# A change to a kernel

A Trainium2 kernel in raw Bass. Each change is traced through the code before it is run; then its result is given, and at the end why.

## The inputs

From the reference program:

~~~python
kernel_name = 'mk_seq_preln_d1_jaxref_r4_61c83c'
_drawn_inputs = setup_inputs
def setup_inputs(seed: int=0):
    np.random.seed(seed)
    _w = jnp.asarray
    def _L0_attn_setup():
        import jax, jax.numpy as jnp
        import numpy as np
        D_MODEL = 256
        N_HEADS = 16
        D_HEAD = D_MODEL // N_HEADS
        B, T = (2, 512)
        EPS = 1e-05
        key = jax.random.key(seed)
        ks = jax.random.split(key, 5)
        s = 1.0 / np.sqrt(D_MODEL)
        return {'x': jax.random.normal(ks[0], (B, T, D_MODEL), dtype=jnp.float32), 'W_q': jax.random.normal(ks[1], (D_MODEL, D_MODEL), dtype=jnp.float32) * s, 'W_k': jax.random.normal(ks[2], (D_MODEL, D_MODEL), dtype=jnp.float32) * s, 'W_v': jax.random.normal(ks[3], (D_MODEL, D_MODEL), dtype=jnp.float32) * s, 'W_o': jax.random.normal(ks[4], (D_MODEL, D_MODEL), dtype=jnp.float32) * s, 'gn_weight': jnp.ones((D_MODEL,), dtype=jnp.float32), 'gn_bias': jnp.zeros((D_MODEL,), dtype=jnp.float32)}
    _L0_attn_in = _L0_attn_setup()
    def _L0_ffn_setup():
        import jax, jax.numpy as jnp
        import numpy as np
        E = 8
        TOPK = 2
        PRIME = 11
        HASH_OFF = 7919
        N_SHARED = 1
        key = jax.random.key(seed)
        ks = jax.random.split(key, 8)
        B, T, C, Hs, Hr = (4, 2048, 256, 512, 256)
        sc = lambda k, shape, fan: jax.random.normal(k, shape, jnp.float32) * fan ** (-0.5)
        return {'x': jax.random.normal(ks[0], (B, T, C), jnp.float32), 't_emb': jax.random.normal(ks[1], (B, C), jnp.float32), 'sw1': sc(ks[2], (C, Hs), C), 'sb1': jnp.zeros((Hs,), jnp.float32), 'sw3': sc(ks[3], (C, Hs), C), 'sb3': jnp.zeros((Hs,), jnp.float32), 'sw2': sc(ks[4], (Hs, C), Hs), 'sb2': jnp.zeros((C,), jnp.float32), 'w1': sc(ks[5], (E, C, Hr), C), 'b1': jnp.zeros((E, Hr), jnp.float32), 'w2': sc(ks[6], (E, Hr, C), Hr), 'b2': jnp.zeros((E, C), jnp.float32)}
    _L0_ffn_in = _L0_ffn_setup()
    _d = {'L0_attn_x': _L0_attn_in['x'], 'L0_attn_W_q': _L0_attn_in['W_q'], 'L0_attn_W_k': _L0_attn_in['W_k'], 'L0_attn_W_v': _L0_attn_in['W_v'], 'L0_attn_W_o': _L0_attn_in['W_o'], 'L0_attn_gn_weight': _L0_attn_in['gn_weight'], 'L0_attn_gn_bias': _L0_attn_in['gn_bias'], 'L0_ffn_t_emb': _L0_ffn_in['t_emb'], 'L0_ffn_sw1': _L0_ffn_in['sw1'], 'L0_ffn_sb1': _L0_ffn_in['sb1'], 'L0_ffn_sw3': _L0_ffn_in['sw3'], 'L0_ffn_sb3': _L0_ffn_in['sb3'], 'L0_ffn_sw2': _L0_ffn_in['sw2'], 'L0_ffn_sb2': _L0_ffn_in['sb2'], 'L0_ffn_w1': _L0_ffn_in['w1'], 'L0_ffn_b1': _L0_ffn_in['b1'], 'L0_ffn_w2': _L0_ffn_in['w2'], 'L0_ffn_b2': _L0_ffn_in['b2']}
    _x0 = _d['L0_attn_x']
    _d['L0_attn_x'] = jax.random.normal(jax.random.fold_in(jax.random.key(seed), 1), (4, 1024, 256), dtype=_x0.dtype)
    del _x0
    return _d
def setup_inputs(seed=0):
    import zlib
    import numpy as np
    out = dict(_drawn_inputs(seed))
    spreads = {'L0_attn_gn_weight': (1.0, 0.2),
     'L0_attn_gn_bias': (0.0, 0.1),
     'L0_ffn_sb1': (0.0, 0.375),
     'L0_ffn_sb3': (0.0, 0.393),
     'L0_ffn_sb2': (0.0, 0.1),
     'L0_ffn_b1': (0.0, 0.503),
     'L0_ffn_b2': (0.0, 0.341)}
    factors = {}
    for name, (base, spread) in spreads.items():
        noise = np.random.default_rng([zlib.crc32(name.encode()), seed]).standard_normal(out[name].shape)
        drawn = base * np.exp(spread * noise) if base else spread * noise
        out[name] = jnp.asarray(drawn.astype(out[name].dtype))
    for name, factor in factors.items():
        out[name] = (out[name] * factor).astype(out[name].dtype)
    return out
~~~

## The kernel

This version passes the check below. Parts that the changes do not touch are left out, as marked.

~~~python
from contextlib import ExitStack
import concourse.bass as bass
from concourse import mybir
F32 = mybir.dt.float32
F32R = mybir.dt.float32r
ALU = mybir.AluOpType
ACT = mybir.ActivationFunctionType
P = 128
NBATCH, T, D = 4, 1024, 256
CB = D // P
NH, DH = 16, 16
EPS = 1e-5
SUPER = 256
NSUP = T // SUPER
TILES = SUPER // P
CH = 64
CPS = SUPER // CH
CPB = T // CH
GROUPS = NH * DH // P
PAIRS = 4
NE = 8
HS, HR = 512, 256
MS, MR = HS // P, HR // P
HALF = T // 2
ORDER = [NE - 1] + list(range(NE - 1))
MASK_COLS = dict(ident=(0, P), blockmask=(P, 2 * P), headmean=(2 * P, 3 * P), causal=(3 * P, 3 * P + CH),
                  parity=(3 * P + CH, 3 * P + CH + 2))
MASK_W = 3 * P + CH + 2
class SplitWeight:
    def __init__(self, nc, ctx, name, shape, lo_first=False):
        if not lo_first:
            self.hi = ctx.enter_context(nc.sbuf_tensor(name + "_hi", shape, F32R))
        with nc.sbuf_tensor(name + "_raw", shape, F32) as self.raw:
            pass
        self.lo = ctx.enter_context(nc.sbuf_tensor(name + "_lo", shape, F32R))
        if lo_first:
            self.hi = ctx.enter_context(nc.sbuf_tensor(name + "_hi", shape, F32R))
    def flat(self, part, first=0, end=None):
        a = part[:, first:end]
        return a.rearrange("p a b -> p (a b)") if len(a.shape) == 3 else a.rearrange("p a b c -> p (a b c)")
def ahead(b, s, k):
    return b + (s + k) // NSUP, (s + k) % NSUP
def moe_retention(nc, xa, xs, wattn, gnw, gnb, sw1, sw3, sw2, w1, w2, sb1, sb3, b1, sb2, b2, decay, masks, out):
    x1_dram = nc.dram_tensor("x1_scratch", [NBATCH, P, NE * D], F32).ap()
    last = NBATCH - 1
    with ExitStack() as ctx:
        def sem(name):
            return ctx.enter_context(nc.semaphore(name))
        banks = [ctx.enter_context(nc.psum_tensor(f"bank{i}", [P, 512], F32)) for i in range(8)]
        p_bank, s_bank, y_bank = banks[0:2], banks[2], banks[3:5]
        a_bank, b_bank, c_bank = banks[5:8]
        last_out_bank = (c_bank, y_bank[0], y_bank[1], s_bank)
        h1_bank, h3_bank = (a_bank, p_bank[0]), (b_bank, p_bank[1])
        t2_bank = (a_bank, b_bank, p_bank[0], p_bank[1])
        e_bank, o_bank = y_bank, (s_bank, c_bank)
        def sb(name, shape, dt=F32, stack=ctx):
            return stack.enter_context(nc.sbuf_tensor(name, shape, dt))
        sw1_split = SplitWeight(nc, ctx, "sw1", [P, CB, HS])
        sw3_split = SplitWeight(nc, ctx, "sw3", [P, CB, HS])
        wo_split = SplitWeight(nc, ctx, "wo", [P, 1, CB, D])
        msk = sb("msk", [P, MASK_W])
# ... lines 62 to 84 left out
        hf = [xres[:, MR * i:MR * (i + 1), :] for i in range(2)]
        with ExitStack() as phase1:
            def sb1_(name, shape, dt=F32):
                return sb(name, shape, dt, phase1)
# ... lines 89 to 118 left out
        sw2_split = SplitWeight(nc, ctx, "sw2", [P, MS, D])
        w2_split = SplitWeight(nc, ctx, "w2", [P, NE, MR, D])
        ghi = [sb("ghi0", [P, MS, HALF], F32R), ghi1]
        glo = [sb("glo0", [P, MS, HALF], F32R), glo1]
        sil = [sb(f"sil{i}", [P, HALF]) for i in range(2)]
        gf = [sb("gf0", [P, HALF]), sb("gf1", [P, HALF]), gf2]
        def const(name):
            return msk[:, slice(*MASK_COLS[name])]
        def expert_buffer(e):
            return 3 if e == NE - 1 else e % 3
        ident, blockmask, headmean, causal, parity = (const(n) for n in ("ident", "blockmask", "headmean", "causal", "parity"))
        wo_hi, wo_lo = wo_split.hi[:, 0], wo_split.lo[:, 0]
        x_landed = [sem(f"x_landed{i}") for i in range(NSUP)]
        w_landed = [sem(f"w{n}_landed") for n in "qkvo"]
        dec0_landed, dec_landed, msk_landed, gn_landed = (sem(n) for n in ("dec0_landed", "dec_landed", "msk_landed", "gn_landed"))
# ... lines 134 to 137 left out
        t_done, xhi_ready, xlo_ready = sem("t_done"), sem("xhi_ready"), sem("xlo_ready")
        q_done, k_done, v_done, kt_done = (sem(n) for n in ("q_done", "k_done", "v_done", "kt_done"))
        keo_ready, y0_moved = sem("keo_ready"), sem("y0_moved")
        sw13_landed, sw13_hi, sw13_lo = sem("sw13_landed"), sem("sw13_hi"), sem("sw13_lo")
        qT_ready, kT_ready, v_copied, ktok_copied, qexp_ready = (
            sem(n) for n in ("qT_ready", "kT_ready", "v_copied", "ktok_copied", "qexp_ready"))
# ... lines 144 to 154 left out
        sw2_landed, sw2_hi, w2_hi, w2_lo = sem("sw2_landed"), sem("sw2_hi"), sem("w2_hi"), sem("w2_lo")
# ... lines 156 to 159 left out
        h1_done, h3_done, sil_ready, gf_ready, ghi_ready, glo_ready = (
            sem(n) for n in ("h1_done", "h3_done", "sil_ready", "gf_ready", "ghi_ready", "glo_ready"))
        e_done, gelu_ready, ehi_ready, elo_ready, slot_done, biased, o_ready = (
            sem(n) for n in ("e_done", "gelu_ready", "ehi_ready", "elo_ready", "slot_done", "biased", "o_ready"))
        block = ctx.enter_context(nc.Block())
        @block.sync
        def _(sp):
            sp.dma_start(xin[0][:], xa[0]).then_inc(x_landed[0], 16)
            sp.dma_start(msk[:], masks).then_inc(msk_landed, 16)
            for i in range(3):
                sp.dma_start(wqkv_split.raw[:, i], wattn[:, i]).then_inc(w_landed[i], 16)
            sp.dma_start(xin[1][:], xa[1]).then_inc(x_landed[1], 16)
            sp.dma_start(dec[:, :, :, 0:SUPER], decay[:, :, :, 0:SUPER]).then_inc(dec0_landed, 16)
            for s in range(2, NSUP):
                sp.dma_start(xin[s][:], xa[s]).then_inc(x_landed[s], 16)
            sp.dma_start(dec[:, :, :, SUPER:T], decay[:, :, :, SUPER:T]).then_inc(dec_landed, 16)
            sp.dma_start(gn_w[:], gnw).then_inc(gn_landed, 16)
            sp.dma_start(gn_b[:], gnb).then_inc(gn_landed, 16)
            sp.dma_start(wo_split.raw[:, 0], wattn[:, 3]).then_inc(w_landed[3], 16)
            sp.dma_start(sw1_split.raw[:], sw1).then_inc(sw13_landed, 16)
            sp.dma_start(sw3_split.raw[:], sw3).then_inc(sw13_landed, 16)
            sp.dma_start(xres[:], xs[0]).then_inc(xres_landed, 16)
            for dst, src in ((s1b, sb1), (s3b, sb3), (r1b, b1)):
# ... lines 183 to 213 left out
            sp.wait_ge(kT_ready, NBATCH * NSUP)
            sp.dma_start(w1_split.raw[:], w1).then_inc(w1_landed, 16)
            next_xres(last)
            sp.wait_ge(y_done, NBATCH * CPB)
            sp.dma_start(sw2_split.raw[:], sw2).then_inc(sw2_landed, 16)
            sp.dma_start(w2_split.raw[:], w2).then_inc(w2_landed, 16)
            store_x1(last)
            sp.wait_ge(x1_stored, NBATCH * 16)
# ... lines 222 to 228 left out
        def _(pe):
            def split_product(o, w, x, first=True, last=True):
                n = len(w)
                for c in range(n):
                    for j, (l, r) in enumerate(((0, 0), (1, 0), (0, 1))):
                        mm = nc.tensor.matmul(o, w[c][l], x[c][r], start=first and c == 0 and j == 0,
                                              stop=last and c == n - 1 and j == 2)
                return mm
            def transpose_x(b, s):
                h = b * NSUP + s
                pe.wait_ge(xn_ready, h + 1)
                if not (isinstance(h, int) and h == 0):
                    pe.wait_ge(v_copied, h)
                for c in range(CB):
                    for t in range(TILES):
                        mm = nc.tensor.transpose(a_bank[:, c * SUPER + t * P:c * SUPER + (t + 1) * P],
                                                 xin[s][:, t, c * P:(c + 1) * P], ident)
                mm.then_inc(t_done, 1)
            def project(b, s):
                h = b * NSUP + s
                static0 = isinstance(h, int) and h == 0
                x = [(xhi[:, c, :], xlo[:, c, :]) for c in range(CB)]
                pe.wait_ge(xlo_ready, h + 1)
                for i, (bank, done) in enumerate(((b_bank, q_done), (c_bank, k_done))):
                    if static0:
                        pe.wait_ge(wlo_ready, i + 1)
                    elif i == 0:
                        pe.wait_ge(ktok_copied, h)
                    else:
                        pe.wait_ge(kT_ready, h)
                        if s == 2 and not (isinstance(b, int) and b == 0):
                            pe.wait_ge(gn_ve, b)
                    for g in range(GROUPS):
                        w = [(wqkv_split.hi[:, i, c, g * P:(g + 1) * P], wqkv_split.lo[:, i, c, g * P:(g + 1) * P]) for c in range(CB)]
                        mm = split_product(bank[:, g * SUPER:(g + 1) * SUPER], w, x)
                    mm.then_inc(done, 1)
                if static0:
                    pe.wait_ge(wlo_ready, 3)
                for t in range(TILES):
                    w = [(xhi[:, c, t * P:(t + 1) * P], xlo[:, c, t * P:(t + 1) * P]) for c in range(CB)]
                    mm = split_product(a_bank[:, t * D:(t + 1) * D], w, [(wqkv_split.hi[:, 2, c, :], wqkv_split.lo[:, 2, c, :]) for c in range(CB)])
                mm.then_inc(v_done, 1)
            def k_by_tokens(b, s):
                h = b * NSUP + s
                pe.wait_ge(kT_ready, h + 1)
                pe.wait_ge(qT_ready, h + 1)
                for t in range(TILES):
                    for g in range(GROUPS):
                        o = (t * GROUPS + g) * P
                        mm = nc.tensor.transpose(b_bank[:, o:o + P], kT[s % 2][:, g, t * P:(t + 1) * P], ident)
                mm.then_inc(kt_done, 1)
            def scores(b, s, c):
                n = (b * NSUP + s) * CPS + c
# ... lines 282 to 286 left out
                for g in range(GROUPS):
                    mm = nc.tensor.matmul(p_bank[c % 2][:, g * PAIRS * CH:(g + 1) * PAIRS * CH],
                                          keo[s % 2][:, c, g, :, :], qexp[s % 2][:, c, g, :, :], start=True, stop=True)
                mm.then_inc(sc_done, 1)
            def retain(b, s, c):
                n = (b * NSUP + s) * CPS + c
# ... lines 293 to 327 left out
            def output(b, j, bank):
# ... lines 329 to 332 left out
                for i in range(2):
                    at = (2 * j + i) * P
                    w = [(yhi[:, c, at:at + P], ylo[:, c, at:at + P]) for c in range(CB)]
                    mm = split_product(bank[:, i * D:(i + 1) * D], w, [(wo_hi[:, c, :], wo_lo[:, c, :]) for c in range(CB)])
                mm.then_inc(o_done, 1)
            def step(b, s, norm=False, out=False):
                static = isinstance(b, int)
                g = b * NSUP + s
                more = [not (static and g + k >= NBATCH * NSUP) for k in range(3)]
                if more[1]:
                    project(*ahead(b, s, 1))
                for c in range(CPS):
                    if c == 0:
                        scores(b, s, 0)
                    if c + 1 < CPS:
                        scores(b, s, c + 1)
                    elif more[1]:
                        k_by_tokens(*ahead(b, s, 1))
                    if out and c == CPS - 1:
                        output(b - 1, c, c_bank)
                    retain(b, s, c)
                    if c == 0 and more[2]:
                        transpose_x(*ahead(b, s, 2))
                    if c == 0 and not more[1]:
                        transpose_x2(0, 0)
                    if norm and c == 1:
                        head_means(b - 1)
                    if norm and c == 2:
                        head_vars(b - 1)
                    if out and c < CPS - 1:
                        output(b - 1, c, c_bank)
                if out:
                    pe.wait_ge(x1_ready, b * 4)
            def transpose_x2(b, half):
                if not (isinstance(b, int) and b == 0) and half == 0:
                    pe.wait_ge(sil_ready, b * 8)
                    pe.wait_ge(gf_ready, b * 8)
                pe.wait_ge(xn2_ready, b * 2 + (half + 1))
                for c in range(CB):
                    for t in range(4):
                        mm = nc.tensor.transpose(t2_bank[2 * half + c][:, t * P:(t + 1) * P],
                                                 xl[:, 4 * half + t, c * P:(c + 1) * P], ident)
                    mm.then_inc(t2_done, 1)
            def shared(b, i):
                half, m = i // MS, i % MS
# ... lines 378 to 382 left out
                for w13, bank, done, read in ((sw1_split, h1_bank, h1_done, sil_ready), (sw3_split, h3_bank, h3_done, gf_ready)):
                    if i >= 2:
                        pe.wait_ge(read, b * 8 + (i - 1))
                    w = [(w13.hi[:, c, m * P:(m + 1) * P], w13.lo[:, c, m * P:(m + 1) * P]) for c in range(CB)]
                    split_product(bank[m % 2][:], w, x).then_inc(done, 1)
            def expert(b, q):
                e = ORDER[q]
                if q >= 2:
                    pe.wait_ge(gelu_ready, b * NE + (q - 1))
                x = [(x2hi[:, c, e * P:(e + 2) * P], x2lo[:, c, e * P:(e + 2) * P]) for c in range(CB)]
                for m in range(MR):
                    w = [(w1_split.hi[:, e, c, m * P:(m + 1) * P], w1_split.lo[:, e, c, m * P:(m + 1) * P]) for c in range(CB)]
                    mm = split_product(e_bank[q % 2][:, m * 2 * P:(m + 1) * 2 * P], w, x)
                mm.then_inc(e_done, 1)
            def slot(b, s):
                if s in (0, 4):
                    pe.wait_ge(glo_ready, b * 8 + (s + 4))
                if s >= 2:
                    pe.wait_ge(o_ready, b * NE + (s - 1))
                half, at = s // 4, slice(s % 4 * P, (s % 4 + 1) * P)
                g = [(ghi[half][:, m, at], glo[half][:, m, at]) for m in range(MS)]
                w = [(sw2_split.hi[:, m, :], sw2_split.lo[:, m, :]) for m in range(MS)]
                if s == 0:
                    pe.wait_ge(elo_ready, b * NE + 2)
                elif s < NE - 1:
                    pe.wait_ge(elo_ready, b * NE + (s + 2))
                for e, part in (((s - 1) % NE, 1), (s, 0)):
                    k = expert_buffer(e)
                    g += [(ehi[k][:, m, part * P:(part + 1) * P], elo[k][:, m, part * P:(part + 1) * P]) for m in range(MR)]
                    w += [(w2_split.hi[:, e, m, :], w2_split.lo[:, e, m, :]) for m in range(MR)]
                split_product(o_bank[s % 2][:, 0:D], g, w).then_inc(slot_done, 1)
            def experts(b, more):
                expert(b, 0)
                expert(b, 1)
                for q in range(2, NE):
                    expert(b, q)
                    slot(b, q - 2)
                if more:
                    transpose_x2(b + 1, 0)
                    transpose_x2(b + 1, 1)
                slot(b, NE - 2)
                slot(b, NE - 1)
            pe.wait_ge(msk_landed, 16)
            transpose_x(0, 0)
            project(0, 0)
            transpose_x(0, 1)
            k_by_tokens(0, 0)
            step(0, 0)
            step(0, 1)
            with pe.Fori(0, NBATCH - 1) as b:
                step(b, 2)
                step(b, 3)
# ... lines 435 to 457 left out
            experts(last, False)
        @block.scalar
        def _(act):
            def high_x(b, s):
                h = b * NSUP + s
                act.wait_ge(t_done, h + 1)
                nc.scalar.activation(xhi[:].rearrange("p c t -> p (c t)"), a_bank[:], ACT.Copy).then_inc(xhi_ready, 1)
            def copy_v(b, s):
                h = b * NSUP + s
                act.wait_ge(v_done, h + 1)
                nc.scalar.activation(vtok[s % 2][:].rearrange("p t g n -> p (t g n)"), a_bank[:], ACT.Copy)
                src = a_bank[:].rearrange("p (t r h e) -> p t r h e", t=TILES, h=2, e=DH)
                dst = vexp[s % 2][:].rearrange("p (t f) r (h e) -> p t f r h e", f=2, h=2)
                for f in range(2):
                    for h2 in range(2):
                        last = nc.scalar.activation(dst[64 * h2:64 * h2 + 64, :, f, :, h2, :],
                                                    src[64 * f:64 * f + 64, :, :, h2, :], ACT.Copy)
                last.then_inc(v_copied, 1)
            def copy_k(b, s):
                h = b * NSUP + s
                act.wait_ge(kt_done, h + 1)
                nc.scalar.activation(ktok[s % 2][:].rearrange("p t g n -> p (t g n)"), b_bank[:], ACT.Copy).then_inc(ktok_copied, 1)
            def spread_q(b, s, pairs):
                h = b * NSUP + s
                if 0 in pairs:
                    act.wait_ge(qT_ready, h + 1)
                for p in pairs:
                    at = slice(32 * p, 32 * p + 32)
                    cp = nc.scalar.activation(qexp[s % 2][at, :, :, p, :], qT[s % 2][at].rearrange("p g (c i) -> p c g i", c=CPS), ACT.Copy)
                if PAIRS - 1 in pairs:
                    cp.then_inc(qexp_ready, 1)
            def copy_y(b, s, c):
                n = (b * NSUP + s) * CPS + c
                act.wait_ge(y_done, n + 1)
                if s == 0 and c == 0 and not (isinstance(b, int) and b == 0):
                    act.wait_ge(y0_moved, b)
                dst = y0[:, :, c * CH:(c + 1) * CH] if s == 0 else yT[:, :, (s * CPS + c) * CH:(s * CPS + c + 1) * CH]
                nc.scalar.activation(dst,
# ... lines 496 to 507 left out
            def step(b, s, norm=False, out=False):
                static = isinstance(b, int)
                g = b * NSUP + s
                more = [not (static and g + k >= NBATCH * NSUP) for k in range(3)]
                if more[1]:
                    copy_v(*ahead(b, s, 1))
                copy_y(b, s, 0)
                if more[2]:
                    high_x(*ahead(b, s, 2))
                if not more[1]:
                    high_w1(0)
                    high_x2(0, 0)
                if more[1]:
                    spread_q(*ahead(b, s, 1), (0, 1))
                copy_y(b, s, 1)
                if more[1]:
                    spread_q(*ahead(b, s, 1), (2, 3))
                copy_y(b, s, 2)
                if more[1]:
                    copy_k(*ahead(b, s, 1))
                else:
                    high_w1(1)
                copy_y(b, s, 3)
                if norm:
                    normalise_y(b - 1)
                    for g in range(GROUPS):
                        high_y(b - 1, g)
            def high_w1(part):
                if part == 0:
                    act.wait_ge(w1_landed, 16)
                es = slice(part * NE // 2, (part + 1) * NE // 2)
                nc.scalar.activation(w1_split.hi[:, es], w1_split.raw[:, es], ACT.Copy).then_inc(w1_hi, 1)
            def high_w2(part):
                if part == 0:
                    act.wait_ge(w2_landed, 16)
                es = slice(part * NE // 2, (part + 1) * NE // 2)
                nc.scalar.activation(w2_split.hi[:, es], w2_split.raw[:, es], ACT.Copy, scale=0.25).then_inc(w2_hi, 1)
            def high_x2(b, half):
                for c in range(CB):
                    j = 2 * half + c
                    act.wait_ge(t2_done, b * 4 + (j + 1))
                    cp = nc.scalar.activation(x2hi[:, c, half * HALF:(half + 1) * HALF], t2_bank[j][:], ACT.Copy)
                    if half == 0:
                        cp = nc.scalar.activation(x2hi[:, c, T:T + P], t2_bank[j][:, 0:P], ACT.Copy)
                    cp.then_inc(x2hi_ready, 1)
            def silu(b, i):
                m = i % MS
                act.wait_ge(h1_done, b * 8 + (i + 1))
                if i >= 2:
                    act.wait_ge(gf_ready, b * 8 + (i - 1))
                nc.scalar.activation(sil[i % 2][:], h1_bank[i % 2][:], ACT.Silu, bias=s1b[:, m:m + 1]).then_inc(sil_ready, 1)
            def high_gate(b, i):
                act.wait_ge(gf_ready, b * 8 + (i + 1))
                nc.scalar.activation(ghi[i // MS][:, i % MS, :], gf[i % 3][:], ACT.Copy).then_inc(ghi_ready, 1)
            def experts(b, more):
                for q in range(NE):
                    e = ORDER[q]
                    act.wait_ge(e_done, b * NE + (q + 1))
                    if q >= 2:
                        act.wait_ge(elo_ready, b * NE + (q - 1))
                    for m in range(MR):
                        ge = nc.scalar.activation(hf[q % 2][:, m, :], e_bank[q % 2][:, m * 2 * P:(m + 1) * 2 * P], ACT.Gelu,
                                                  bias=r1b[:, e, m:m + 1])
                    ge.then_inc(gelu_ready, 1)
                    act.wait_ge(gelu_ready, b * NE + (q + 1))
                    nc.scalar.activation(ehi[expert_buffer(e)][:], hf[q % 2][:], ACT.Copy).then_inc(ehi_ready, 1)
                if more:
                    high_x2(b + 1, 0)
                    high_x2(b + 1, 1)
            high_x(0, 0)
            for i in range(3):
                act.wait_ge(w_landed[i], 16)
                nc.scalar.activation(wqkv_split.hi[:, i], wqkv_split.raw[:, i], ACT.Copy).then_inc(whi_ready, 1)
            act.wait_ge(cleared, 4)
            copy_v(0, 0)
            high_x(0, 1)
            spread_q(0, 0, range(PAIRS))
            copy_k(0, 0)
            act.wait_ge(w_landed[3], 16)
            nc.scalar.activation(wo_hi, wo_split.raw[:, 0], ACT.Copy).then_inc(whi_ready, 1)
            step(0, 0)
            act.wait_ge(sw13_landed, 32)
            for w in (sw1_split, sw3_split):
                nc.scalar.activation(w.hi[:], w.raw[:], ACT.Copy).then_inc(sw13_hi, 1)
            step(0, 1)
            with act.Fori(0, NBATCH - 1) as b:
# ... lines 594 to 604 left out
            high_y(last, 0)
            silu(0, 2)
            high_y(last, 1)
            high_gate(0, 1)
            silu(0, 3)
            high_gate(0, 2)
            silu(0, 4)
            high_gate(0, 3)
            act.wait_ge(sw2_landed, 16)
            nc.scalar.activation(sw2_split.hi[:], sw2_split.raw[:], ACT.Copy, scale=0.5).then_inc(sw2_hi, 1)
            silu(0, 5)
            high_gate(0, 4)
            high_w2(0)
            silu(0, 6)
            high_gate(0, 5)
            high_w2(1)
            silu(0, 7)
            high_gate(0, 6)
            high_gate(0, 7)
            act.wait_ge(x1_stored, NBATCH * 16)
            with act.Fori(0, last) as b:
                experts(b, True)
                for i in range(2 * MS):
                    silu(b + 1, i)
                    if i:
                        high_gate(b + 1, i - 1)
                high_gate(b + 1, 2 * MS - 1)
            experts(last, False)
        @block.vector
        def _(dve):
            def passed(s, value):
                dve.wait_ge(s, value)
                dve.sem_inc(dve_passed, 1)
            def ln_sums(b, s):
                h = b * NSUP + s
                dve.wait_ge(x_landed[s], (b + 1) * 16)
                for t in range(TILES):
                    st = nc.vector.bn_stats(ln_st[:, t, :], xin[s][:, t, :])
                st.then_inc(ln_stats, 1)
                passed(ln_stats, h + 1)
                for t in range(TILES):
                    ag = nc.vector.bn_aggr(ln_mv[:, t, :], ln_st[:, t, :])
                ag.then_inc(ln_aggr, 1)
                dve.wait_ge(ln_aggr, h + 1)
                nc.vector.tensor_scalar(ln_ve[:], ln_mv[:, :, 1], EPS, None, ALU.add).then_inc(ln_var, 1)
            def ln_apply(b, s):
                h = b * NSUP + s
                dve.wait_ge(ln_rstd, h + 1)
                for t in range(TILES):
                    ts = nc.vector.tensor_scalar(xin[s][:, t, :], xin[s][:, t, :], ln_mv[:, t, 0:1], ln_r[:, t:t + 1],
                                                 ALU.subtract, ALU.mult)
                ts.then_inc(xn_ready, 1)
            def spread_k(b, s, odd):
                h = b * NSUP + s
                if odd == 0:
                    dve.wait_ge(kT_ready, h + 1)
                k = kT[s % 2][:].rearrange("p g (c j) -> p c g j", c=CPS)
                ts = nc.vector.tensor_scalar(keo[s % 2][:, :, :, odd, :], k, parity[:, odd:odd + 1], None, ALU.mult)
                if odd:
                    ts.then_inc(keo_ready, 1)
            def low_x(b, s):
                h = b * NSUP + s
                dve.wait_ge(xhi_ready, h + 1)
                nc.vector.tensor_tensor(xlo[:].rearrange("p c t -> p (c t)"), a_bank[:],
                                        xhi[:].rearrange("p c t -> p (c t)").bitcast(F32), ALU.subtract).then_inc(xlo_ready, 1)
            def decay_qk(b, s, i):
                h = b * NSUP + s
                dst, bank, done, ready = ((qT, b_bank, q_done, qT_ready), (kT, c_bank, k_done, kT_ready))[i]
                dve.wait_ge(done, h + 1)
                nc.vector.tensor_tensor(dst[s % 2][:], bank[:].rearrange("p (g t) -> p g t", g=GROUPS),
                                        dec[:, i, :, s * SUPER:(s + 1) * SUPER], ALU.mult).then_inc(ready, 1)
            def mask_scores(b, s, c):
                n = (b * NSUP + s) * CPS + c
                dve.wait_ge(sc_done, n + 1)
                nc.vector.tensor_tensor(pm[c % 2][:], p_bank[c % 2][:].rearrange("p (a i) -> p a i", i=CH),
                                        causal.unsqueeze(1).broadcast_to([P, 2 * PAIRS, CH]), ALU.mult).then_inc(pm_ready, 1)
            def mask_state(b, s, c):
                m = s * CPS + c
# ... lines 683 to 718 left out
            def residual(b, j, bank):
                if j == 0:
                    dve.wait_ge(xres_landed, (b + 1) * 16)
                dve.wait_ge(o_done, b * 4 + (j + 1))
                part = xres[:, 2 * j:2 * j + 2, :].rearrange("p s d -> p (s d)")
                nc.vector.tensor_tensor(part, bank[:], part, ALU.add).then_inc(x1_ready, 1)
# ... lines 725 to 781 left out
            def ln2_sums(b, half):
                if half == 0:
                    dve.wait_ge(xl_landed, (b + 1) * 16)
                for t in range(4):
                    bs = nc.vector.bn_stats(ln2_st[:, t, :], xl[:, 4 * half + t, :])
                bs.then_inc(ln2_stats, 1)
                passed(ln2_stats, b * 2 + (half + 1))
                for t in range(4):
                    ag = nc.vector.bn_aggr(ln2_mv[:, t, :], ln2_st[:, t, :])
                ag.then_inc(ln2_aggr, 1)
                dve.wait_ge(ln2_aggr, b * 2 + (half + 1))
                nc.vector.tensor_scalar(ln2_ve[:], ln2_mv[:, :, 1], EPS, None, ALU.add).then_inc(ln2_var, 1)
# ... lines 794 to 799 left out
            def low_x2(b, half):
                for c in range(CB):
# ... lines 802 to 808 left out
                    tt.then_inc(x2lo_ready, 1)
            def gate(b, i):
                m = i % MS
                if i >= 3:
                    dve.wait_ge(glo_ready, b * 8 + (i - 2))
                dve.wait_ge(h3_done, b * 8 + (i + 1))
                dve.wait_ge(sil_ready, b * 8 + (i + 1))
                nc.vector.scalar_tensor_tensor(gf[i % 3][:], h3_bank[i % 2][:], s3b[:, m:m + 1], sil[i % 2][:],
                                               ALU.add, ALU.mult).then_inc(gf_ready, 1)
            def low_gate(b, i):
                half, m = i // MS, i % MS
                dve.wait_ge(ghi_ready, b * 8 + (i + 1))
                nc.vector.tensor_tensor(glo[half][:, m, :], gf[i % 3][:], ghi[half][:, m, :].bitcast(F32),
                                        ALU.subtract).then_inc(glo_ready, 1)
            def low_expert(b, q):
                k = expert_buffer(ORDER[q])
                dve.wait_ge(ehi_ready, b * NE + (q + 1))
                nc.vector.tensor_tensor(elo[k][:], hf[q % 2][:], ehi[k][:].bitcast(F32), ALU.subtract).then_inc(elo_ready, 1)
            def add_slot(b, s):
                if s == 0:
                    dve.wait_ge(biased, b + 1)
                dve.wait_ge(slot_done, b * NE + (s + 1))
                nc.vector.tensor_tensor(xr[:, s, :], o_bank[s % 2][:, 0:D], xr[:, s, :], ALU.add).then_inc(o_ready, 1)
            def experts(b, more):
                low_expert(b, 0)
                low_expert(b, 1)
                for q in range(2, NE):
                    if more and q in (2, 4):
                        ln2_sums(b + 1, q // 2 - 1)
                    low_expert(b, q)
                    if more and q in (2, 4):
                        ln2_apply(b + 1, q // 2 - 1)
                    add_slot(b, q - 2)
                if more:
                    low_x2(b + 1, 0)
                    low_x2(b + 1, 1)
                add_slot(b, NE - 2)
                add_slot(b, NE - 1)
            def low_w2(w, hi_done, scale, first, end):
                dve.wait_ge(*hi_done)
                nc.vector.scalar_tensor_tensor(w.flat(w.lo, first, end), w.flat(w.raw, first, end), scale,
                                               w.flat(w.hi, first, end).bitcast(F32), ALU.mult, ALU.subtract).then_inc(w2_lo, 1)
            for i in range(2):
                nc.vector.memset(vexp[i][:], 0.0).then_inc(cleared, 1)
            ln_sums(0, 0)
            ln_apply(0, 0)
            ln_sums(0, 1)
            ln_apply(0, 1)
            low_x(0, 0)
            def low_w(i):
                w, j = (wqkv_split, i) if i < 3 else (wo_split, 0)
                lo, raw, hi = w.lo[:, j], w.raw[:, j], w.hi[:, j]
                dve.wait_ge(whi_ready, i + 1)
                nc.vector.tensor_tensor(lo, raw, hi.bitcast(F32), ALU.subtract).then_inc(wlo_ready, 1)
            for i in range(3):
                low_w(i)
            dve.wait_ge(msk_landed, 16)
            dve.wait_ge(dec0_landed, 16)
            decay_qk(0, 0, 0)
            decay_qk(0, 0, 1)
            spread_k(0, 0, 0)
            spread_k(0, 0, 1)
            low_x(0, 1)
            low_w(3)
            dve.wait_ge(gn_landed, 32)
            dve.wait_ge(dec_landed, 16)
            step(0, 0)
            step(0, 1)
            with dve.Fori(0, NBATCH - 1) as b:
# ... lines 878 to 892 left out
            low_y(last, 0)
            gate(0, 2)
            low_y(last, 1)
            low_gate(0, 1)
            gate(0, 3)
            low_gate(0, 2)
            for j in range(4):
                residual(last, j, last_out_bank[j])
            gate(0, 4)
            low_gate(0, 3)
            gate(0, 5)
            low_gate(0, 4)
            low_w2(sw2_split, (sw2_hi, 1), 0.5, 0, MS)
            gate(0, 6)
            low_gate(0, 5)
            low_w2(w2_split, (w2_hi, 1), 0.25, 0, NE // 2)
            gate(0, 7)
            low_gate(0, 6)
            low_gate(0, 7)
            low_w2(w2_split, (w2_hi, 2), 0.25, NE // 2, NE)
            with dve.Fori(0, last) as b:
                experts(b, True)
                for i in range(2 * MS):
                    gate(b + 1, i)
                    if i:
                        low_gate(b + 1, i - 1)
                low_gate(b + 1, 2 * MS - 1)
            experts(last, False)
        @block.gpsimd
        def _(pool):
            def passed(s, value):
                pool.wait_ge(s, value)
                pool.sem_inc(pool_passed, 1)
# ... lines 926 to 928 left out
            def gn_power(b):
                pool.wait_ge(gn_ve, b + 1)
                nc.gpsimd.tensor_tensor(y_r[:], y_ve[:], minus_half[:, 0:GROUPS], ALU.pow).then_inc(gn_rstd, 1)
            def move_y0(b):
                if not (isinstance(b, int) and b == 0):
                    passed(yn_ready, b * GROUPS)
                passed(y_copied, b * CPB + CPS)
                nc.gpsimd.tensor_copy(yT[:, :, 0:SUPER], y0[:]).then_inc(y0_moved, 1)
            def step(b, s, norm=False, out=False):
                static = isinstance(b, int)
                g = b * NSUP + s
                if not (static and g + 2 >= NBATCH * NSUP):
                    ln_power(*ahead(b, s, 2))
                if norm:
                    gn_power(b - 1)
                if s == 1:
                    move_y0(b)
            def ln2_power(b, half):
                pool.wait_ge(ln2_var, b * 2 + (half + 1))
                nc.gpsimd.tensor_tensor(ln2_r[:], ln2_ve[:], minus_half[:], ALU.pow).then_inc(ln2_rstd, 1)
            def experts(b, more):
                pool.wait_ge(xr_landed, (b + 1) * 16)
                nc.gpsimd.tensor_tensor(xr[:], xr[:], slot_bias[:], ALU.add).then_inc(biased, 1)
                if more:
                    ln2_power(b + 1, 0)
                    ln2_power(b + 1, 1)
            def low_w(w, hi_ready, count, first, end, done):
                passed(hi_ready, count)
                nc.gpsimd.tensor_tensor(w.flat(w.lo, first, end), w.flat(w.raw, first, end),
                                        w.flat(w.hi, first, end).bitcast(F32), ALU.subtract).then_inc(done, 1)
            def slot_biases():
                pool.wait_ge(bias_landed, 32)
                nc.gpsimd.tensor_scalar(sbias[:], sbias[:], 0.5, None, ALU.mult)
                nc.gpsimd.tensor_copy(bias7[:], slot_bias[:, NE - 1, :]).then_inc(bias_part, 1)
                for i, s in enumerate(reversed(range(NE))):
                    pool.wait_ge(bias_part, i + 1)
                    before = slot_bias[:, s - 1, :] if s else bias7[:]
                    nc.gpsimd.tensor_tensor(slot_bias[:, s, :], slot_bias[:, s, :], before, ALU.add).then_inc(bias_part, 1)
                passed(bias_part, NE + 1)
                nc.gpsimd.tensor_scalar(slot_bias[:], slot_bias[:], 0.25, None, ALU.mult).then_inc(bias_part, 1)
                pool.wait_ge(bias_part, NE + 2)
                nc.gpsimd.tensor_tensor(slot_bias[:], slot_bias[:], sbias[:].unsqueeze(1).broadcast_to([P, NE, D]),
                                        ALU.add).then_inc(bias_ready, 1)
            nc.gpsimd.memset(minus_half[:], -0.5).then_inc(half_set, 1)
            pool.wait_ge(half_set, 1)
# ... lines 974 to 984 left out
                step(b + 1, 0, norm=True)
                step(b + 1, 1, out=True)
            step(NBATCH - 1, 2)
            step(NBATCH - 1, 3)
            ln2_power(0, 0)
            ln2_power(0, 1)
            slot_biases()
            for part in range(4):
                if part == 2:
                    gn_power(last)
                low_w(w1_split, w1_hi, part // 2 + 1, part * NE // 4, (part + 1) * NE // 4, w1_lo)
            pool.wait_ge(bias_ready, 1)
            with pool.Fori(0, last) as b:
                experts(b, True)
            experts(last, False)
def constants():
    import numpy as np
    residue = np.array([3 * s % NE for s in range(NE)])
# ... lines 1003 to 1012 left out
    masks[:, slice(*MASK_COLS["causal"])] = np.tile(time[None, :] >= time[:, None], (2, 1))
    masks[:, slice(*MASK_COLS["parity"])] = (np.arange(P)[:, None] // DH % 2) == np.arange(2)[None, :]
    return decay, masks, residue
def kernel(**inputs):
# ... lines 1017 to 1021 left out
    def by_partition(w):
        return w.reshape(-1, P, w.shape[-1]).transpose(1, 0, 2)
# ... lines 1024 to 1047 left out
    args = {k: nc.dram_tensor(k, v.shape, mybir.dt.from_np(v.dtype), kind="ExternalInput").ap() for k, v in arrays.items()}
    out = nc.dram_tensor("out", [NBATCH, P, NE * D], F32, kind="ExternalOutput").ap()
# ... lines 1050 to 1054 left out
~~~

## The check

Each version is built for the chip and then run in the instruction-level simulator with its race detector on. The run must end, and the outputs must be finite and agree with the reference within bounds. A version can fail by a data race, a semaphore race, a deadlock, NaN or inf, wrong values, a read of memory that it has not written, or a refusal by the build. The simulator fills memory that was never written with NaN and refuses most reads of bytes that still belong to an earlier tile.

## Change 1, to the kernel above

~~~diff
--- before.py
+++ after.py
@@ -52,7 +52,7 @@
         last_out_bank = (c_bank, y_bank[0], y_bank[1], s_bank)
         h1_bank, h3_bank = (a_bank, p_bank[0]), (b_bank, p_bank[1])
         t2_bank = (a_bank, b_bank, p_bank[0], p_bank[1])
-        e_bank, o_bank = y_bank, (s_bank, c_bank)
+        e_bank, o_bank = (*y_bank, a_bank, b_bank), (s_bank, c_bank)
         def sb(name, shape, dt=F32, stack=ctx):
             return stack.enter_context(nc.sbuf_tensor(name, shape, dt))
         sw1_split = SplitWeight(nc, ctx, "sw1", [P, CB, HS])
@@ -124,6 +124,8 @@
         gf = [sb("gf0", [P, HALF]), sb("gf1", [P, HALF]), gf2]
         def const(name):
             return msk[:, slice(*MASK_COLS[name])]
+        def t_bank(h):
+            return p_bank[0] if isinstance(h, int) and h == 1 else a_bank
         def expert_buffer(e):
             return 3 if e == NE - 1 else e % 3
         ident, blockmask, headmean, causal, parity = (const(n) for n in ("ident", "blockmask", "headmean", "causal", "parity"))
@@ -166,8 +168,6 @@
         def _(sp):
             sp.dma_start(xin[0][:], xa[0]).then_inc(x_landed[0], 16)
             sp.dma_start(msk[:], masks).then_inc(msk_landed, 16)
-            for i in range(3):
-                sp.dma_start(wqkv_split.raw[:, i], wattn[:, i]).then_inc(w_landed[i], 16)
             sp.dma_start(xin[1][:], xa[1]).then_inc(x_landed[1], 16)
             sp.dma_start(dec[:, :, :, 0:SUPER], decay[:, :, :, 0:SUPER]).then_inc(dec0_landed, 16)
             for s in range(2, NSUP):
@@ -236,12 +236,13 @@
                 return mm
             def transpose_x(b, s):
                 h = b * NSUP + s
+                bank = t_bank(h)
                 pe.wait_ge(xn_ready, h + 1)
-                if not (isinstance(h, int) and h == 0):
+                if not (isinstance(h, int) and h <= 1):
                     pe.wait_ge(v_copied, h)
                 for c in range(CB):
                     for t in range(TILES):
-                        mm = nc.tensor.transpose(a_bank[:, c * SUPER + t * P:c * SUPER + (t + 1) * P],
+                        mm = nc.tensor.transpose(bank[:, c * SUPER + t * P:c * SUPER + (t + 1) * P],
                                                  xin[s][:, t, c * P:(c + 1) * P], ident)
                 mm.then_inc(t_done, 1)
             def project(b, s):
@@ -365,8 +366,7 @@
                     pe.wait_ge(x1_ready, b * 4)
             def transpose_x2(b, half):
                 if not (isinstance(b, int) and b == 0) and half == 0:
-                    pe.wait_ge(sil_ready, b * 8)
-                    pe.wait_ge(gf_ready, b * 8)
+                    pe.wait_ge(gelu_ready, b * NE)
                 pe.wait_ge(xn2_ready, b * 2 + (half + 1))
                 for c in range(CB):
                     for t in range(4):
@@ -387,12 +387,15 @@
                     split_product(bank[m % 2][:], w, x).then_inc(done, 1)
             def expert(b, q):
                 e = ORDER[q]
-                if q >= 2:
-                    pe.wait_ge(gelu_ready, b * NE + (q - 1))
+                if q == 2:
+                    pe.wait_ge(sil_ready, b * 8 + 8)
+                    pe.wait_ge(gf_ready, b * 8 + 8)
+                elif q >= 4:
+                    pe.wait_ge(gelu_ready, b * NE + (q - 3))
                 x = [(x2hi[:, c, e * P:(e + 2) * P], x2lo[:, c, e * P:(e + 2) * P]) for c in range(CB)]
                 for m in range(MR):
                     w = [(w1_split.hi[:, e, c, m * P:(m + 1) * P], w1_split.lo[:, e, c, m * P:(m + 1) * P]) for c in range(CB)]
-                    mm = split_product(e_bank[q % 2][:, m * 2 * P:(m + 1) * 2 * P], w, x)
+                    mm = split_product(e_bank[q % 4][:, m * 2 * P:(m + 1) * 2 * P], w, x)
                 mm.then_inc(e_done, 1)
             def slot(b, s):
                 if s in (0, 4):
@@ -412,11 +415,12 @@
                     w += [(w2_split.hi[:, e, m, :], w2_split.lo[:, e, m, :]) for m in range(MR)]
                 split_product(o_bank[s % 2][:, 0:D], g, w).then_inc(slot_done, 1)
             def experts(b, more):
-                expert(b, 0)
-                expert(b, 1)
-                for q in range(2, NE):
+                for q in range(3):
                     expert(b, q)
-                    slot(b, q - 2)
+                for q in range(3, NE):
+                    expert(b, q)
+                    slot(b, q - 3)
+                slot(b, NE - 3)
                 if more:
                     transpose_x2(b + 1, 0)
                     transpose_x2(b + 1, 1)
@@ -424,8 +428,8 @@
                 slot(b, NE - 1)
             pe.wait_ge(msk_landed, 16)
             transpose_x(0, 0)
+            transpose_x(0, 1)
             project(0, 0)
-            transpose_x(0, 1)
             k_by_tokens(0, 0)
             step(0, 0)
             step(0, 1)
@@ -461,7 +465,7 @@
             def high_x(b, s):
                 h = b * NSUP + s
                 act.wait_ge(t_done, h + 1)
-                nc.scalar.activation(xhi[:].rearrange("p c t -> p (c t)"), a_bank[:], ACT.Copy).then_inc(xhi_ready, 1)
+                nc.scalar.activation(xhi[:].rearrange("p c t -> p (c t)"), t_bank(h)[:], ACT.Copy).then_inc(xhi_ready, 1)
             def copy_v(b, s):
                 h = b * NSUP + s
                 act.wait_ge(v_done, h + 1)
@@ -565,24 +569,32 @@
                     act.wait_ge(e_done, b * NE + (q + 1))
                     if q >= 2:
                         act.wait_ge(elo_ready, b * NE + (q - 1))
+                    if q >= 4:
+                        act.wait_ge(slot_done, b * NE + (q - 2))
                     for m in range(MR):
-                        ge = nc.scalar.activation(hf[q % 2][:, m, :], e_bank[q % 2][:, m * 2 * P:(m + 1) * 2 * P], ACT.Gelu,
+                        ge = nc.scalar.activation(hf[q % 2][:, m, :], e_bank[q % 4][:, m * 2 * P:(m + 1) * 2 * P], ACT.Gelu,
                                                   bias=r1b[:, e, m:m + 1])
                     ge.then_inc(gelu_ready, 1)
                     act.wait_ge(gelu_ready, b * NE + (q + 1))
                     nc.scalar.activation(ehi[expert_buffer(e)][:], hf[q % 2][:], ACT.Copy).then_inc(ehi_ready, 1)
+                    if q == 1:
+                        high_gate(b, 2 * MS - 1)
                 if more:
                     high_x2(b + 1, 0)
                     high_x2(b + 1, 1)
-            high_x(0, 0)
+            for i in range(3):
+                act.dma_start(wqkv_split.raw[:, i], wattn[:, i]).then_inc(w_landed[i], 16)
             for i in range(3):
                 act.wait_ge(w_landed[i], 16)
                 nc.scalar.activation(wqkv_split.hi[:, i], wqkv_split.raw[:, i], ACT.Copy).then_inc(whi_ready, 1)
+                if i == 1:
+                    high_x(0, 0)
+            act.wait_ge(v_done, 1)
+            high_x(0, 1)
+            copy_k(0, 0)
             act.wait_ge(cleared, 4)
+            spread_q(0, 0, range(PAIRS))
             copy_v(0, 0)
-            high_x(0, 1)
-            spread_q(0, 0, range(PAIRS))
-            copy_k(0, 0)
             act.wait_ge(w_landed[3], 16)
             nc.scalar.activation(wo_hi, wo_split.raw[:, 0], ACT.Copy).then_inc(whi_ready, 1)
             step(0, 0)
@@ -608,19 +620,15 @@
             high_gate(0, 1)
             silu(0, 3)
             high_gate(0, 2)
-            silu(0, 4)
             high_gate(0, 3)
             act.wait_ge(sw2_landed, 16)
             nc.scalar.activation(sw2_split.hi[:], sw2_split.raw[:], ACT.Copy, scale=0.5).then_inc(sw2_hi, 1)
-            silu(0, 5)
-            high_gate(0, 4)
             high_w2(0)
-            silu(0, 6)
-            high_gate(0, 5)
             high_w2(1)
-            silu(0, 7)
-            high_gate(0, 6)
-            high_gate(0, 7)
+            silu(0, 4)
+            for i in range(5, 8):
+                silu(0, i)
+                high_gate(0, i - 1)
             act.wait_ge(x1_stored, NBATCH * 16)
             with act.Fori(0, last) as b:
                 experts(b, True)
@@ -628,7 +636,6 @@
                     silu(b + 1, i)
                     if i:
                         high_gate(b + 1, i - 1)
-                high_gate(b + 1, 2 * MS - 1)
             experts(last, False)
         @block.vector
         def _(dve):
@@ -665,7 +672,7 @@
             def low_x(b, s):
                 h = b * NSUP + s
                 dve.wait_ge(xhi_ready, h + 1)
-                nc.vector.tensor_tensor(xlo[:].rearrange("p c t -> p (c t)"), a_bank[:],
+                nc.vector.tensor_tensor(xlo[:].rearrange("p c t -> p (c t)"), t_bank(h)[:],
                                         xhi[:].rearrange("p c t -> p (c t)").bitcast(F32), ALU.subtract).then_inc(xlo_ready, 1)
             def decay_qk(b, s, i):
                 h = b * NSUP + s
@@ -832,6 +839,7 @@
             def experts(b, more):
                 low_expert(b, 0)
                 low_expert(b, 1)
+                low_gate(b, 2 * MS - 1)
                 for q in range(2, NE):
                     if more and q in (2, 4):
                         ln2_sums(b + 1, q // 2 - 1)
@@ -853,22 +861,23 @@
             ln_sums(0, 0)
             ln_apply(0, 0)
             ln_sums(0, 1)
-            ln_apply(0, 1)
-            low_x(0, 0)
             def low_w(i):
                 w, j = (wqkv_split, i) if i < 3 else (wo_split, 0)
                 lo, raw, hi = w.lo[:, j], w.raw[:, j], w.hi[:, j]
                 dve.wait_ge(whi_ready, i + 1)
                 nc.vector.tensor_tensor(lo, raw, hi.bitcast(F32), ALU.subtract).then_inc(wlo_ready, 1)
-            for i in range(3):
-                low_w(i)
+            low_w(0)
+            ln_apply(0, 1)
+            low_x(0, 0)
+            low_w(1)
+            low_w(2)
             dve.wait_ge(msk_landed, 16)
             dve.wait_ge(dec0_landed, 16)
             decay_qk(0, 0, 0)
             decay_qk(0, 0, 1)
+            low_x(0, 1)
             spread_k(0, 0, 0)
             spread_k(0, 0, 1)
-            low_x(0, 1)
             low_w(3)
             dve.wait_ge(gn_landed, 32)
             dve.wait_ge(dec_landed, 16)
@@ -896,27 +905,24 @@
             low_gate(0, 1)
             gate(0, 3)
             low_gate(0, 2)
-            for j in range(4):
-                residual(last, j, last_out_bank[j])
+            low_gate(0, 3)
+            low_w2(sw2_split, (sw2_hi, 1), 0.5, 0, MS)
+            residual(last, 0, last_out_bank[0])
+            residual(last, 1, last_out_bank[1])
+            low_w2(w2_split, (w2_hi, 1), 0.25, 0, NE // 2)
+            residual(last, 2, last_out_bank[2])
+            residual(last, 3, last_out_bank[3])
             gate(0, 4)
-            low_gate(0, 3)
-            gate(0, 5)
-            low_gate(0, 4)
-            low_w2(sw2_split, (sw2_hi, 1), 0.5, 0, MS)
-            gate(0, 6)
-            low_gate(0, 5)
-            low_w2(w2_split, (w2_hi, 1), 0.25, 0, NE // 2)
-            gate(0, 7)
-            low_gate(0, 6)
-            low_gate(0, 7)
             low_w2(w2_split, (w2_hi, 2), 0.25, NE // 2, NE)
+            for i in range(5, 8):
+                gate(0, i)
+                low_gate(0, i - 1)
             with dve.Fori(0, last) as b:
                 experts(b, True)
                 for i in range(2 * MS):
                     gate(b + 1, i)
                     if i:
                         low_gate(b + 1, i - 1)
-                low_gate(b + 1, 2 * MS - 1)
             experts(last, False)
         @block.gpsimd
         def _(pool):
@@ -956,7 +962,7 @@
                 passed(hi_ready, count)
                 nc.gpsimd.tensor_tensor(w.flat(w.lo, first, end), w.flat(w.raw, first, end),
                                         w.flat(w.hi, first, end).bitcast(F32), ALU.subtract).then_inc(done, 1)
-            def slot_biases():
+            def slot_bias_sums():
                 pool.wait_ge(bias_landed, 32)
                 nc.gpsimd.tensor_scalar(sbias[:], sbias[:], 0.5, None, ALU.mult)
                 nc.gpsimd.tensor_copy(bias7[:], slot_bias[:, NE - 1, :]).then_inc(bias_part, 1)
@@ -964,6 +970,7 @@
                     pool.wait_ge(bias_part, i + 1)
                     before = slot_bias[:, s - 1, :] if s else bias7[:]
                     nc.gpsimd.tensor_tensor(slot_bias[:, s, :], slot_bias[:, s, :], before, ALU.add).then_inc(bias_part, 1)
+            def slot_bias_means():
                 passed(bias_part, NE + 1)
                 nc.gpsimd.tensor_scalar(slot_bias[:], slot_bias[:], 0.25, None, ALU.mult).then_inc(bias_part, 1)
                 pool.wait_ge(bias_part, NE + 2)
@@ -988,11 +995,12 @@
             step(NBATCH - 1, 3)
             ln2_power(0, 0)
             ln2_power(0, 1)
-            slot_biases()
+            slot_bias_sums()
             for part in range(4):
                 if part == 2:
                     gn_power(last)
                 low_w(w1_split, w1_hi, part // 2 + 1, part * NE // 4, (part + 1) * NE // 4, w1_lo)
+            slot_bias_means()
             pool.wait_ge(bias_ready, 1)
             with pool.Fori(0, last) as b:
                 experts(b, True)
~~~

### Trace

1. The diff, in order.
- `e_bank` grows from `y_bank` to y0, y1, `a_bank`, `b_bank`.
- New `t_bank(h)`: `p_bank[0]` for static h = 1, otherwise `a_bank`.
- SP drops the three `wqkv_split.raw` DMAs; ACT issues them (`w_landed`).
- `transpose_x` uses `t_bank` and skips the `v_copied` wait for static h <= 1.
- `transpose_x2` waits on `gelu_ready` instead of `sil_ready`/`gf_ready`.
- `expert` has new waits and `q % 4`; slots trail experts by three.
- The PE prologue runs `transpose_x(0, 1)` before `project(0, 0)`.
- ACT: `high_x` uses `t_bank`; `experts` gains a `slot_done` wait and `high_gate(b, 7)`; prologue and tail are reordered, with `copy_v(0, 0)` now last before the `wo` work.
- DVE: `low_x` uses `t_bank`; `low_gate(b, 7)` moves into `experts`; prologue and tail are reordered.
- Pool: `slot_biases` is split in two.

2. Weight loads. Each `w_landed[i]` still has one DMA and one increment of 16. ACT issues all three before its first `act.wait_ge(w_landed[i], 16)`, so no wait blocks its own DMA. A DMA from ACT is a legal HWDGE issue.

3. Expert banks. Does q = 2 overwrite live h1 data in `a_bank`? It waits `sil_ready` and `gf_ready` at `b * 8 + 8`, so silu 7 and gate 7 have read. q = 4 reuses y0 and waits gelu 1 (q = 0); q = 7 reuses `b_bank` and waits gelu 4 (q = 3). The next batch's `transpose_x2` waits `gelu_ready` for all 8 of the previous batch, covering q = 6 and 7 in a/b; the p banks follow from q = 2's earlier wait on the same queue. Closed.

4. The `ehi` buffers. ORDER is 7,0,1,...,6, on buffers 3,0,1,2,0,1,2,0. q = 4 replaces expert 0, which slots 0 and 1 read; ACT waits `slot_done` 2. q = 7 replaces expert 3, read by slots 3 and 4; the wait is 5. Both counts match.
Can this wait deadlock? Gelu 7 needs slot 4, which PE issues after expert 7. Expert 7 needs only gelu 4. Slot 4 needs elo 6, o_ready 3 and glo 8. DVE has run `add_slot(2)` at q = 4, `low_expert(5)` at q = 5, and `low_gate(b, 7)` before q = 2. At the front, gelu 4 needs slot 1, elo 3 and no o_ready. There is no cycle.

5. Gate counters. `high_gate` runs 4, 5, 6 in the tail and 7 inside `experts`; `low_gate` has the same order, so each batch still gives eight increments. `silu(b + 1, 0)` overwrites `sil[0]` after `high_gate(b, 7)` waited `gf_ready` at `b * 8 + 8`. `gate(b + 1, 1)` overwrites gf[1] after `low_gate(b, 7)`, itself behind `ghi_ready`. Good.

6. Tail reordering. `low_w2` keeps its three increments in order. `residual(last, j)` still precedes gate 4. The high parts of sw2 and w2 are now written sooner; whether their addresses cover `yhi` cannot be judged, because the phase1 allocations and PE lines 435 to 457 are left out.

7. Prologue, `xhi`/`xlo` and `p_bank[0]`. `high_x(0, 1)` overwrites `xhi` after `act.wait_ge(v_done, 1)`, so `project(0, 0)` and its input `low_x(0, 0)` are finished. `low_x(0, 1)` waits `xhi_ready` 2, behind that same `v_done`. `scores(0, 0, 0)` writes `p_bank[0]` after `project(0, 1)` waited `xlo_ready` 2, hence after both readers. These close.

8. Prologue, `a_bank`. The V part of `project(0, 0)` writes `a_bank` and raises `v_done` to 1. Its reader is `copy_v(0, 0)`: one ACT copy of `a_bank[:]` to `vtok`, then four through `src`, ending in `v_copied` 1. The next PE write to `a_bank` used to be `transpose_x(0, 1)`, behind `v_copied` >= 1. That transpose now targets `p_bank[0]` and skips the wait.
Which PE write to `a_bank` comes next, and what holds it? PE runs `k_by_tokens(0, 0)` (`b_bank`), then `step(0, 0)`, whose first call is `project(0, 1)`. Its V loop writes `a_bank[:, t * D:(t + 1) * D]` for t = 0, 1, the whole 512 columns.

9. Following the waits of `project(0, 1)`, h = 1 and `static0` false: `xlo_ready` >= 2, `ktok_copied` >= 1, `kT_ready` >= 1. The `gn_ve` wait needs s == 2. The V loop has only the `wlo_ready` wait under `static0`.
Does any of these imply `copy_v(0, 0)`? ACT order is `high_x(0, 1)`, `copy_k(0, 0)`, `cleared`, `spread_q`, then `copy_v(0, 0)`. `xlo_ready` 2 follows from `high_x(0, 1)`; `ktok_copied` 1 comes from `copy_k`; `kT_ready` 1 comes from DVE. All three are raised by work before `copy_v(0, 0)`. No semaphore from `spread_q` or `copy_v` is waited on before the V matmuls.

10. Consequence. After `copy_k`, ACT has four `spread_q` copies and then five reads of `a_bank`, while PE has Q and K products and then V writes into `a_bank`. Nothing orders the two engines. The Trainium skill's PSUM page makes TensorE writing while ScalarE reads the same bank and quadrant a collision, not an arbitrated access. If PE gets there first, vtok and vexp also take the wrong tile's V. `transpose_x(0, 2)` waits `v_copied` 2, but comes after this write.

11. The Pool split. `slot_bias_means` keeps `passed(bias_part, NE + 1)` and still precedes `pool.wait_ge(bias_ready, 1)`. The `bias_part` chain is the same sequence with w1 work between; it closes.

12. Weighing. The expert rotation, gate moves and bias split hold in the printed lines. The removed `v_copied` >= 1 protected the V write as well as the moved transpose, and no new wait replaces it. The unordered pair arises at the first `step(0, 0)`, before any other doubtful place. The forecast is a data race on `a_bank`, between the V matmuls of `project(0, 1)` and the reads in `copy_v(0, 0)`.

Verdict before the run: it fails with a data race (chance of passing: 5 in 100).

### Result

The version failed with a data race.

~~~text
PsumBankConflict: PSUM bank conflict (core 0): PE WRITE(bank5) and the earlier Activation READ(bank5) both use PSUM bank 5, partitions 0-31, and nothing orders them: the earlier instruction is Activation instruction #16 and engine PE is only synchronized with Activation instructions through #9.
Prior Instruction I-2396 : ACT Activation out=[dt.float32@vexp0_set+65552:[[1024, 64], [512, 2], [32, 8], [1, 16]]] in=[dt.float32@bank5_set+16:[[512, 64], [32, 16], [1, 16]], 0, 1, 0] func=ActivationFunctionType.Copy 
Current Instruction I-290 :  PE Matmult out=[dt.float32@bank5_set:[[512, 128], [1, 256]]] in=[dt.float32r@wqkv_hi_set+1024:[[1536, 128], [1, 256]], dt.float32r@xhi_set:[[512, 128], [1, 128]]] start_tensor_calc=True stop_tensor_calc=False tile_size=(128, 128) tile_position=(0, 0) 
~~~

## Trying a fix

Steps 8 to 10 found this fault. Bank5 is `a_bank`; Activation #16, I-2396, is a `vexp0` copy in `copy_v(0, 0)`; PE I-290 is the first V product of `project(0, 1)`. PE knows ACT only through #9. The V writes need `v_copied` >= 1.

~~~diff
--- before.py
+++ after.py
@@ -266,4 +266,6 @@
                 if static0:
                     pe.wait_ge(wlo_ready, 3)
+                elif isinstance(h, int) and h == 1:
+                    pe.wait_ge(v_copied, 1)
                 for t in range(TILES):
                     w = [(xhi[:, c, t * P:(t + 1) * P], xlo[:, c, t * P:(t + 1) * P]) for c in range(CB)]
~~~

The wait puts all five `a_bank` reads of `copy_v(0, 0)` before the V writes; later tiles keep the wait in `transpose_x`. It cannot deadlock in the printed lines: `copy_v(0, 0)` needs `v_done` 1, `cleared` 4, `kt_done` 1 and `qT_ready` 1, all supplied before the PE stops there. The earlier writes of the high weights in the tail remain the main risk, since their addresses and the PE order rest on left-out lines. Chance of passing: 85 in 100.

The patched version passed the check.

The pass confirms that one wait ends the conflict; the patched version was not run on a chip. It cures the fault, giving up the overlap of these V products with `copy_v(0, 0)`. The wait could also stand at the start of `project(0, 1)`, holding Q and K too. "all supplied before the PE stops there" is unproven for `cleared` 4: the printed memsets give 2, and nothing printed ties the other two increments to PE's place; that guessed at left-out lines.

## Why change 1 failed

Before the change `transpose_x(0, 1)` stood ahead of `project(0, 1)` on PE and waited for `v_copied` >= 1, so PE's program order carried that wait on to the V write. Restoring it in the moved transpose would deadlock, because `project(0, 0)`, which raises `v_done`, now comes later on PE.

The deciding rule is in the PSUM page of the Trainium skill: accesses of two engines to one bank and quadrant must be ordered. On a chip, by that page, an overlap reports `PSUM_COLLISION` and can return wrong reads; a PE write that lands first replaces V (not run).

The trace in hindsight. The forecast was right, by the real cause. Steps 8 and 9 decided it, and both hold: they followed the next PE write to the old bank into the V loop and checked each remaining wait against ACT's order.

Step 6 left open, on omitted lines, whether the earlier sw2 and w2 writes cover live bytes. The patched version keeps that order and passed, so the simulator accepts it. It likewise keeps the expert rotation, gate moves and bias split that steps 3 to 5 and 11 closed. No second fault showed.

To carry over. When a change moves a tile to another PSUM bank and drops its wait, find the next write to the old bank, on whichever engine, and check that a remaining wait, or a chain of waits, orders it after the old bank's last reader.
